# A change to a kernel

A Trainium2 kernel in Tile for eight cores. Each change is traced through the code before it is run; then its result is given, and at the end why.

## The inputs

From the reference program:

~~~python
kernel_name = 'mk_adaln_ffn_d1_seqx_r4_4d2ea3'
~~~

The reference program's inputs, by name, type and shape, before any split over the cores:

~~~text
x: bfloat16 [8, 256, 512]
cond_2048: bfloat16 [8, 512]
L0_cond_W_emb: bfloat16 [512, 1024]
L0_cond_b_emb: bfloat16 [1024]
L0_cond_g_norm: bfloat16 [512]
L0_cond_W_qkv: bfloat16 [512, 1536]
L0_cond_g_q: bfloat16 [32]
L0_cond_g_k: bfloat16 [32]
L0_cond_W_out: bfloat16 [512, 512]
L0_ffn_w1: bfloat16 [1408, 512]
L0_ffn_w2: bfloat16 [512, 1408]
L0_ffn_w3: bfloat16 [1408, 512]
~~~

## The kernel

This version passes the check below.

~~~python
from contextlib import ExitStack
from concourse import mybir
from concourse.kernels.custom_comms.operand import get_peer_info
from concourse.libnrt import ArmIdentity
BF16 = mybir.dt.bfloat16
F16 = mybir.dt.float16
F32 = mybir.dt.float32
I32 = mybir.dt.int32
ALU = mybir.AluOpType
ACT = mybir.ActivationFunctionType
AX = mybir.AxisListType
ENG = mybir.EngineType
CORES = ("core_a", "core_b", "hbm")
GROUPS = [list(range(8))]
MAGIC = 1536.0
NW = 1408 * 512
SAFE_LOGIT = 70.0
PIECES = [(0, slice(0, 256)), (0, slice(256, 512)), (1, slice(0, 256)), (1, slice(256, 512))]
def input_shard_spec():
    return {
        "x": (CORES, None, None),
        "cond_2048": (CORES, None),
        "L0_ffn_w1": (CORES, None),
        "L0_ffn_w2": (CORES, None),
        "L0_ffn_w3": (CORES, None),
    }
def kernel(tc, ins, outs):
    nc = tc.nc
    x_d, cond_d = ins["x"], ins["cond_2048"]
    wemb_d, bemb_d, gn_d = ins["L0_cond_W_emb"], ins["L0_cond_b_emb"], ins["L0_cond_g_norm"]
    wqkv_d, gq_d, gk_d, wout_d = ins["L0_cond_W_qkv"], ins["L0_cond_g_q"], ins["L0_cond_g_k"], ins["L0_cond_W_out"]
    w1_d, w2_d, w3_d = ins["L0_ffn_w1"], ins["L0_ffn_w2"], ins["L0_ffn_w3"]
    out = outs[0]
    logical_pa = {a.logical: a.pa for a in (ArmIdentity(k, n=128) for k in range(128))}
    with ExitStack() as stack, tc.sbuf_pool(name="c", bufs=1) as cp, \
            tc.sbuf_pool(name="wk", bufs=2) as wk, \
            tc.psum_pool(name="pq", bufs=2) as pq, \
            tc.psum_pool(name="ps", bufs=2) as ps, \
            tc.psum_pool(name="pt", bufs=2) as pt, \
            tc.manual_schedule(engines={ENG.PE, ENG.Activation, ENG.DVE}):
        cvec = cp.tile([4, 128], BF16, name="cvec")
        nc.scalar.dma_start(out=cvec[:], in_=cond_d[0].rearrange("(a b) -> a b", b=128))
        x_sb = cp.tile([128, 2, 512], BF16, name="x_sb")
        nc.sync.dma_start(out=x_sb[:], in_=x_d[0].rearrange("(t p) d -> p t d", p=128))
        gvec = cp.tile([12, 128], BF16, name="gvec")
        nc.scalar.dma_start(out=gvec[0:4, :], in_=gn_d[:].rearrange("(a b) -> a b", b=128))
        nc.scalar.dma_start(out=gvec[4:12, :], in_=bemb_d[:].rearrange("(a b) -> a b", b=128))
        wemb = cp.tile([128, 4, 1024], BF16, name="wemb")
        we_r = wemb_d[:, :].rearrange("(b p) c -> p b c", p=128)
        for i in range(2):
            nc.sync.dma_start(out=wemb[:, :, i * 512:(i + 1) * 512], in_=we_r[:, :, i * 512:(i + 1) * 512])
        wqkv = cp.tile([128, 4, 1536], BF16, name="wqkv")
        wq_r = wqkv_d[:, :].rearrange("(b p) c -> p b c", p=128)
        def load_qk(h):
            for c in range(2):
                cs = slice(c * 512 + h * 256, c * 512 + h * 256 + 256)
                nc.sync.dma_start(out=wqkv[:, :, cs], in_=wq_r[:, :, cs])
        w13s = cp.tile([88, 2, 2, 512], BF16, name="w13s")
        w2s = cp.tile([64, 1408], BF16, name="w2s")
        load_qk(0)
        nc.sync.dma_start(out=w13s[:, 0], in_=w1_d[:, :].rearrange("(i p) d -> p i d", p=88))
        nc.sync.dma_start(out=w13s[:, 1], in_=w3_d[:, :].rearrange("(i p) d -> p i d", p=88))
        load_qk(1)
        w2f = cp.tile([128, 704], BF16, name="w2f")
        nc.sync.dma_start(out=w2f[:], in_=w2_d[:, :].flatten().rearrange("(p f) -> p f", p=128))
        nc.sync.dma_start(out=wqkv[:, :, 1024:1536], in_=wq_r[:, :, 1024:1536])
        nc.sync.dma_start(out=w2s[:], in_=w2_d[:, :])
        wout = cp.tile([128, 4, 512], BF16, name="wout")
        nc.sync.dma_start(out=wout[:], in_=wout_d[:, :].rearrange("(b p) c -> p b c", p=128))
        warm = cp.tile([128, 512], BF16, name="warm")
        nc.vector.memset(warm[:], 0.0)
        onesb = cp.tile([128, 128], BF16, name="onesb")
        nc.vector.memset(onesb[:], 1.0)
        ident = cp.tile([128, 128], BF16, name="ident")
        nc.gpsimd.affine_select(out=ident[:], in_=onesb[:], pattern=[[-1, 128]], compare_op=ALU.is_equal,
                                fill=0.0, base=0, channel_multiplier=1)
        qvec = cp.tile([2, 4, 32], BF16, name="qvec")
        nc.gpsimd.dma_start(out=qvec[0:1], in_=gq_d[None, None, :].broadcast_to([1, 4, 32]))
        nc.gpsimd.dma_start(out=qvec[1:2], in_=gk_d[None, None, :].broadcast_to([1, 4, 32]))
        grow = cp.tile([1, 2, 32], BF16, name="grow")
        nc.gpsimd.dma_start(out=grow[:, 0, :], in_=gq_d[None, :])
        nc.gpsimd.dma_start(out=grow[:, 1, :], in_=gk_d[None, :])
        ones = cp.tile([128, 128], F32, name="ones")
        nc.vector.memset(ones[:], 1.0)
        eps6 = cp.tile([128, 1], F32, name="eps6")
        nc.vector.memset(eps6[:], 1e-6)
        magic = cp.tile([128, 1], F32, name="magic")
        nc.vector.memset(magic[:], MAGIC)
        nmagic = cp.tile([128, 1], F32, name="nmagic")
        nc.vector.memset(nmagic[:], -MAGIC)
        ident16 = cp.tile([128, 128], F16, name="ident16")
        nc.gpsimd.tensor_copy(out=ident16[:], in_=ident[:])
        ind = cp.tile([128, 28], BF16, name="ind")
        nc.vector.memset(ind[:], 0.0)
        e128 = cp.tile([128, 4, 32], BF16, name="e128")
        nc.vector.memset(e128[:], 1.0 / 32)
        e4 = cp.tile([128, 4], BF16, name="e4")
        nc.vector.memset(e4[:], 1.0 / 32)
        e5 = cp.tile([128, 4], BF16, name="e5")
        nc.gpsimd.affine_select(out=e5[:], in_=e4[:], pattern=[[-32, 4]], compare_op=ALU.is_ge,
                                fill=0.0, base=0, channel_multiplier=1)
        nc.gpsimd.affine_select(out=ind[:, 12:16], in_=e5[:], pattern=[[32, 4]], compare_op=ALU.is_ge,
                                fill=0.0, base=31, channel_multiplier=-1)
        e6 = cp.tile([128, 4, 32], BF16, name="e6")
        nc.gpsimd.affine_select(out=e6[:], in_=e128[:], pattern=[[-32, 4], [0, 32]], compare_op=ALU.is_ge,
                                fill=0.0, base=0, channel_multiplier=1)
        blk = cp.tile([128, 4, 32], BF16, name="blk")
        nc.gpsimd.affine_select(out=blk[:], in_=e6[:], pattern=[[32, 4], [0, 32]], compare_op=ALU.is_ge,
                                fill=0.0, base=31, channel_multiplier=-1)
        ones_big = cp.tile([16, 512], F16, name="ones_big")
        nc.vector.memset(ones_big[:], 1.0)
        bc = cp.tile([16, 4, 4, 32], F16, name="bc")
        nc.gpsimd.affine_select(out=bc[:].rearrange("p a b c -> p (a b) c"),
                                in_=ones_big[:].rearrange("p (a c) -> p a c", c=32),
                                pattern=[[-1, 16], [0, 32]],
                                compare_op=ALU.is_equal, fill=0.0, base=0, channel_multiplier=1)
        sums = cp.tile([128, 3], F32, name="sums")
        nc.vector.memset(sums[:], 0.0)
        v_sb = cp.tile([128, 2, 16, 33], BF16, name="v_sb")
        nc.gpsimd.memset(v_sb[:, :, :, 32:33], 1.0)
        nc.scalar.preload_act_table_set("natural_log_exp_and_others")
        def keep_warm(n, pool=None, tag="s"):
            w_ps = (pool or ps).tile([128, 512], F32, name="w_ps", tag=tag)
            for _ in range(n):
                nc.tensor.matmul(w_ps[:], lhsT=warm[:, 0:128], rhs=warm[:], start=True, stop=True)
        keep_warm(8)
        ssq = cp.tile([128, 2], F32, name="ssq")
        xr = cp.tile([128, 2, 512], BF16, name="xr")
        xrs = cp.tile([128, 2], F32, name="xrs")
        xln = cp.tile([128, 2], F32, name="xln")
        junk = wk.tile([128, 2, 512], BF16, name="junk", tag="junk")
        nc.scalar.activation(out=junk[:, 0, :], in_=x_sb[:, 0, :], func=ACT.Square, accum_out=ssq[:, 0:1])
        nc.vector.scalar_tensor_tensor(out=junk[:, 1, :], in0=x_sb[:, 1, :], scalar=1.0, in1=x_sb[:, 1, :],
                                       op0=ALU.mult, op1=ALU.mult, accum_out=ssq[:, 1:2])
        nc.scalar.activation(out=xln[:], in_=ssq[:], func=ACT.Ln, scale=1.0 / 512, bias=eps6[:])
        nc.scalar.activation(out=xrs[:], in_=xln[:], func=ACT.Exp, scale=-0.5)
        c_ps = pt.tile([128, 4], BF16, name="c_ps", tag="t")
        nc.tensor.transpose(c_ps[:], cvec[:], ident[0:4, 0:4])
        keep_warm(1)
        cond_b = cp.tile([128, 4], BF16, name="cond_b")
        nc.vector.tensor_copy(out=cond_b[:], in_=c_ps[:])
        xT_ps = [pt.tile([128, 4, 128], BF16, name="xT_ps", tag="t") for _ in range(2)]
        xT = cp.tile([128, 4, 256], BF16, name="xT")
        xnT = cp.tile([128, 4, 256], BF16, name="xnT")
        ss_ps = [pq.tile([128, 4], F32, name="ss_ps", tag="q") for _ in range(2)]
        def matvec(i):
            for c in range(4):
                for b in range(4):
                    nc.tensor.matmul(ss_ps[i][:, c:c + 1],
                                     lhsT=wemb[:, b, i * 512 + c * 128:i * 512 + (c + 1) * 128],
                                     rhs=cond_b[:, b:b + 1], start=b == 0, stop=b == 3)
        def xflip(t):
            nc.vector.tensor_scalar(out=xr[:, t, :], in0=x_sb[:, t, :], scalar1=xrs[:, t:t + 1], scalar2=None,
                                    op0=ALU.mult)
            for b in range(4):
                nc.tensor.transpose(xT_ps[t][:, b, :], xr[:, t, b * 128:(b + 1) * 128], ident[:])
            if t == 0:
                nc.scalar.copy(out=xT[:, :, 0:128], in_=xT_ps[0][:])
        matvec(0)
        keep_warm(1)
        xflip(0)
        xflip(1)
        keep_warm(1)
        matvec(1)
        nc.vector.tensor_copy(out=xT[:, :, 128:256], in_=xT_ps[1][:])
        g_ps = pt.tile([128, 12], BF16, name="g_ps", tag="t")
        nc.tensor.transpose(g_ps[:], gvec[:], ident[0:12, 0:12])
        gb = cp.tile([128, 12], F32, name="gb")
        nc.vector.tensor_copy(out=gb[:], in_=g_ps[:])
        ss = cp.tile([128, 8], F32, name="ss")
        nc.vector.tensor_tensor(out=ss[:, 0:4], in0=ss_ps[0][:], in1=gb[:, 4:8], op=ALU.add)
        nc.vector.tensor_tensor(out=ss[:, 4:8], in0=ss_ps[1][:], in1=gb[:, 8:12], op=ALU.add)
        a_sc = cp.tile([128, 4], F32, name="a_sc")
        nc.vector.scalar_tensor_tensor(out=a_sc[:], in0=ss[:, 0:4], scalar=1.0, in1=gb[:, 0:4],
                                       op0=ALU.add, op1=ALU.mult)
        q_ps = pt.tile([128, 2], BF16, name="q_ps", tag="t")
        nc.tensor.transpose(q_ps[:], qvec[:].rearrange("p a b -> p (a b)"), ident[0:2, 0:2])
        keep_warm(2)
        for b in range(4):
            nc.vector.tensor_scalar(out=xnT[:, b, :], in0=xT[:, b, :], scalar1=a_sc[:, b:b + 1],
                                    scalar2=ss[:, 4 + b:5 + b], op0=ALU.mult, op1=ALU.add)
        gq_b = cp.tile([128, 2], F32, name="gq_b")
        nc.vector.tensor_copy(out=gq_b[:], in_=q_ps[:])
        gqk = cp.tile([128, 1], F32, name="gqk")
        nc.vector.scalar_tensor_tensor(out=gqk[:], in0=gq_b[:, 0:1], scalar=32 ** -0.5, in1=gq_b[:, 1:2],
                                       op0=ALU.mult, op1=ALU.mult)
        gprod = cp.tile([1, 32], F32, name="gprod")
        gmax = cp.tile([1, 1], F32, name="gmax")
        flag = cp.tile([1, 1], I32, name="flag")
        def flag_of():
            nc.vector.tensor_tensor(out=gprod[:], in0=grow[:, 0, :], in1=grow[:, 1, :], op=ALU.mult)
            nc.vector.tensor_reduce(out=gmax[:], in_=gprod[:], axis=AX.X, op=ALU.max, apply_absolute_value=True)
            nc.vector.tensor_scalar(out=flag[:], in0=gmax[:], scalar1=32 ** 0.5, scalar2=SAFE_LOGIT, op0=ALU.mult,
                                    op1=ALU.is_gt)
        def abs_sum(eng, src, col):
            p, n = src.shape
            if eng is nc.scalar:
                junk2 = wk.tile([128, 1024], BF16, name="junk2", tag="junk2")
                nc.scalar.activation(out=junk2[0:p, 0:n], in_=src, func=ACT.Abs, accum_out=sums[0:p, col:col + 1])
            else:
                nc.vector.tensor_reduce(out=sums[0:p, col:col + 1], in_=src, axis=AX.X, op=ALU.add,
                                        apply_absolute_value=True)
        qk_ps, qk_sb, qkn_sb, rms, rstds, pTs, sq_sb, bc_pss = {}, {}, {}, {}, {}, {}, {}, {}
        o_tok = cp.tile([128, 2, 512], BF16, name="o_tok")
        oT = cp.tile([128, 4, 256], BF16, name="oT")
        def proj(g, h):
            if h == 0:
                if g < 2:
                    qk_ps[g] = pq.tile([128, 512], F32, name="qk_ps", tag="q")[:]
                else:
                    qk_ps[g] = pt.tile([128, 512], F32, name="qk_ps2", tag="t")[:]
            for b in range(4):
                nc.tensor.matmul(qk_ps[g][:, h * 256:(h + 1) * 256],
                                 lhsT=wqkv[:, b, h * 512 + g * 128:h * 512 + (g + 1) * 128],
                                 rhs=xnT[:, b, :], start=b == 0, stop=b == 3)
        def evac(g, eng):
            qk_sb[g] = cp.tile([128, 512], BF16, name=f"qk_sb{g}")
            if eng is nc.scalar:
                nc.scalar.copy(out=qk_sb[g][:], in_=qk_ps[g])
            else:
                nc.vector.tensor_copy(out=qk_sb[g][:], in_=qk_ps[g])
        def squares(g, eng):
            sq_sb[g] = wk.tile([128, 512], BF16, name="sq", tag="sq")
            eng.tensor_tensor(out=sq_sb[g][:], in0=qk_sb[g][:], in1=qk_sb[g][:], op=ALU.mult)
        def direct_squares(g):
            sq_sb[g] = wk.tile([128, 512], BF16, name="sq", tag="sq")
            nc.scalar.activation(out=sq_sb[g][:], in_=qk_ps[g], func=ACT.Square)
        def direct_ln(g):
            if g == 0:
                rstds["ms"] = ps.tile([128, 2, 512], F32, name="ms_ps", tag="s")
            ms_ps = rstds["ms"][:, g, :]
            nc.tensor.matmul(ms_ps, lhsT=blk[:].rearrange("p a b -> p (a b)"), rhs=sq_sb[g][:], start=True,
                             stop=True)
            rstds["ln", g] = wk.tile([128, 512], F32, name="dln", tag="dln")
            nc.scalar.activation(out=rstds["ln", g][:], in_=ms_ps, func=ACT.Ln, bias=eps6[:])
        def direct_exp(g):
            rstds["d", g] = wk.tile([128, 512], F32, name="drs", tag="drs")
            nc.scalar.activation(out=rstds["d", g][:], in_=rstds["ln", g][:], func=ACT.Exp, scale=-0.5)
        def sumsq(g):
            if g == 2:
                rms[1] = pt.tile([16, 256], F32, name="rms_ps", tag="t")
            for h in range(2):
                o = 12 - 4 * (2 * h + g % 2)
                nc.tensor.matmul(rms[1][:], lhsT=ind[:, o:o + 16], rhs=sq_sb[g][:, h * 256:(h + 1) * 256],
                                 start=(g == 2 and h == 0), stop=(g == 3 and h == 1))
        def rstd_of(half):
            rln = wk.tile([16, 256], F32, name="rln", tag="rln")
            nc.scalar.activation(out=rln[:], in_=rms[half][:], func=ACT.Ln, bias=eps6[0:16, :])
            rstd = cp.tile([16, 256], F16, name=f"rstd{half}")
            nc.scalar.activation(out=rstd[:], in_=rln[:], func=ACT.Exp, scale=-0.5)
            rstds[half] = rstd
        v_pss = {}
        def vproj(t, bs=(0, 1, 2, 3)):
            if bs[0] == 0:
                v_pss[t] = pt.tile([128, 512], F32, name="v_ps2", tag="t")
            for b in bs:
                nc.tensor.matmul(v_pss[t][:], lhsT=xnT[:, b, t * 128:(t + 1) * 128], rhs=wqkv[:, b, 1024:1536],
                                 start=b == 0, stop=b == 3)
        def vevac(t):
            nc.vector.tensor_copy(out=v_sb[:, t, :, 0:32], in_=v_pss[t][:].rearrange("p (h d) -> p h d", d=32))
        def spread(g):
            bc_ps = pq.tile([128, 512], F32, name="bc_ps", tag="q")
            bc_pss[g] = bc_ps
            for h in range(2):
                nc.tensor.matmul(bc_ps[:, h * 256:(h + 1) * 256],
                                 lhsT=bc[:, 2 * h + g % 2].rearrange("p a b -> p (a b)"), rhs=rstds[g // 2][:],
                                 start=True, stop=True)
        def qknorm(g):
            src, scl = (qk_ps[g], rstds["d", g]) if g < 2 else (qk_sb[g], bc_pss[g])
            qkn = cp.tile([128, 512], BF16, name=f"qkn{g}")
            qkn_sb[g] = qkn
            nc.vector.scalar_tensor_tensor(out=qkn[:, 0:256], in0=src[:, 0:256], scalar=gqk[:, 0:1],
                                           in1=scl[:, 0:256], op0=ALU.mult, op1=ALU.mult)
            nc.vector.tensor_tensor(out=qkn[:, 256:512], in0=src[:, 256:512], in1=scl[:, 256:512], op=ALU.mult)
        def scores(g, pr):
            qkn = qkn_sb[g]
            s_ps = ps.tile([128, 2, 2, 256], F32, name="s_ps", tag="s")
            for kt in range(2):
                for i in range(2):
                    r = 32 * (2 * pr + i)
                    nc.tensor.matmul(s_ps[:, i, kt, :], lhsT=qkn[r:r + 32, 256 + kt * 128:256 + (kt + 1) * 128],
                                     rhs=qkn[r:r + 32, 0:256], start=True, stop=True)
            pT = wk.tile([128, 2, 2, 256], BF16, name="pT", tag="pT", bufs=4)
            nc.scalar.activation(out=pT[:].rearrange("p i k q -> p (i k q)"),
                                 in_=s_ps[:].rearrange("p i k q -> p (i k q)"), func=ACT.Exp)
            for i in range(2):
                for kt in range(2):
                    for t in range(2):
                        pTs[g, 2 * pr + i, kt, t] = pT[:, i, kt, t * 128:(t + 1) * 128]
        def scores2(pr, t):
            s_ps = ps.tile([128, 2, 2, 2, 128], F32, name="s_ps", tag="s")
            for gg in range(2):
                qkn = qkn_sb[2 + gg]
                for kt in range(2):
                    for i in range(2):
                        r = 32 * (2 * pr + i)
                        nc.tensor.matmul(s_ps[:, i, gg, kt, :],
                                         lhsT=qkn[r:r + 32, 256 + kt * 128:256 + (kt + 1) * 128],
                                         rhs=qkn[r:r + 32, t * 128:(t + 1) * 128], start=True, stop=True)
            pT = wk.tile([128, 2, 2, 2, 128], BF16, name="pT2", tag="pT2", bufs=4)
            nc.scalar.activation(out=pT[:].rearrange("p i g k q -> p (i g k q)"),
                                 in_=s_ps[:].rearrange("p i g k q -> p (i g k q)"), func=ACT.Exp)
            for i in range(2):
                for kt in range(2):
                    for gg in range(2):
                        pTs[2 + gg, 2 * pr + i, kt, t] = pT[:, i, gg, kt, :]
        o_pss, oT_pss = {}, {}
        def pv(t, gs, pool, tag):
            o_ps = o_pss[t, gs] = pool.tile([128, len(gs), 4, 33], F32, name="o_ps", tag=tag)
            for k, g in enumerate(gs):
                for j in range(4):
                    for kt in range(2):
                        nc.tensor.matmul(o_ps[:, k, j, 0:33], lhsT=pTs[g, j, kt, t], rhs=v_sb[:, kt, 4 * g + j, :],
                                         start=kt == 0, stop=kt == 1)
        def normalise(t, gs):
            o_ps, n = o_pss[t, gs], len(gs)
            rc = wk.tile([128, n, 4, 1], F32, name=f"rc{n}", tag=f"rc{n}")
            nc.vector.reciprocal(out=rc[:], in_=o_ps[:, :, :, 32:33])
            nc.vector.tensor_tensor(
                out=o_tok[:, t, gs[0] * 128:(gs[-1] + 1) * 128].rearrange("p (j d) -> p j d", d=32),
                in0=o_ps[:, :, :, 0:32].rearrange("p g j d -> p (g j) d"),
                in1=rc[:].rearrange("p g j o -> p (g j) o").broadcast_to([128, 4 * n, 32]), op=ALU.mult)
        def flip(t, gs, eng=None):
            oT_ps = pt.tile([128, len(gs), 128], BF16, name="oT_ps", tag="t")
            for k, g in enumerate(gs):
                nc.tensor.transpose(oT_ps[:, k, :], o_tok[:, t, g * 128:(g + 1) * 128], ident[:])
            dst = oT[:, gs[0]:gs[-1] + 1, t * 128:(t + 1) * 128]
            if eng is nc.scalar:
                nc.scalar.copy(out=dst, in_=oT_ps[:])
            else:
                nc.vector.tensor_copy(out=dst, in_=oT_ps[:])
        def attend_with_max(t, g, j):
            qkn, r = qkn_sb[g], 32 * j
            s_ps = ps.tile([128, 256], F32, name="sm_ps", tag="s")
            nc.tensor.matmul(s_ps[:], lhsT=qkn[r:r + 32, t * 128:(t + 1) * 128], rhs=qkn[r:r + 32, 256:512],
                             start=True, stop=True)
            negm = wk.tile([128, 1], F32, name="negm", tag="negm")
            nc.vector.tensor_reduce(out=negm[:], in_=s_ps[:], axis=AX.X, op=ALU.max, negate=True)
            pm = wk.tile([128, 256], BF16, name="pm", tag="pm")
            nc.scalar.activation(out=pm[:], in_=s_ps[:], func=ACT.Exp, bias=negm[:])
            pm_ps = pt.tile([128, 2, 128], BF16, name="pm_ps", tag="t")
            for kt in range(2):
                nc.tensor.transpose(pm_ps[:, kt, :], pm[:, kt * 128:(kt + 1) * 128], ident[:])
            pmT = wk.tile([128, 2, 128], BF16, name="pmT", tag="pmT")
            nc.vector.tensor_copy(out=pmT[:], in_=pm_ps[:])
            om_ps = pt.tile([128, 33], F32, name="om_ps", tag="t")
            for kt in range(2):
                nc.tensor.matmul(om_ps[:], lhsT=pmT[:, kt, :], rhs=v_sb[:, kt, 4 * g + j, :], start=kt == 0,
                                 stop=kt == 1)
            rcm = wk.tile([128, 1], F32, name="rcm", tag="rcm")
            nc.vector.reciprocal(out=rcm[:], in_=om_ps[:, 32:33])
            nc.vector.tensor_scalar(out=o_tok[:, t, g * 128 + r:g * 128 + r + 32], in0=om_ps[:, 0:32],
                                    scalar1=rcm[:], scalar2=None, op0=ALU.mult)
        pay13 = [cp.tile([128, 2, 4, 88], BF16, name=f"pay13{i}") for i in range(2)]
        pay2 = cp.tile([128, 11, 64], BF16, name="pay2")
        wall13 = [cp.tile([128, 8, 2, 4, 88], BF16, name=f"wall13{i}") for i in range(2)]
        wall2 = cp.tile([128, 8, 11, 64], BF16, name="wall2")
        mean = cp.tile([128, 4], F32, name="mean")
        nmean = cp.tile([128, 4], F32, name="nmean")
        rmean = cp.tile([128, 4], F32, name="rmean")
        every = [cp.tile([128, 8, n], F32, name=f"every{n}") for n in (2, 1)]
        wqs = {}
        def send_sums(i):
            src = sums[:, 0:2] if i == 0 else sums[:, 2:3]
            inc = cc.remote_dma_broadcast_einops(every[i][:], src, remote_sem=cc.sems[3 + i],
                                                 repeat="R p f -> S p R f")
            cc.wait_inc(cc.sems[3 + i], inc, acquire=[every[i][:]])
        def means(i):
            cs = slice(0, 2) if i == 0 else slice(2, 3)
            m_ps = pt.tile([128, 2 - i], F32, name="m_ps", tag="t")
            for r in range(8):
                nc.tensor.matmul(m_ps[:], lhsT=ones[:], rhs=every[i][:, r, :], start=r == 0, stop=r == 7)
            nc.vector.tensor_scalar(out=mean[:, cs], in0=m_ps[:], scalar1=1.0 / NW, scalar2=1e-5, op0=ALU.mult,
                                    op1=ALU.max)
            nc.vector.tensor_scalar(out=nmean[:, cs], in0=mean[:, cs], scalar1=-1.0, scalar2=None, op0=ALU.mult)
            nc.vector.reciprocal(out=rmean[:, cs], in_=mean[:, cs])
        def wquant13(i):
            wcl = wk.tile([88, 2, 512], BF16, name="wcl", tag="wcl")
            wq = wk.tile([88, 2, 512], F16, name="wq", tag="wq")
            for w in range(2):
                nc.vector.tensor_scalar(out=wcl[:, w], in0=w13s[:, w, i], scalar1=mean[0:88, w:w + 1],
                                        scalar2=nmean[0:88, w:w + 1], op0=ALU.min, op1=ALU.max)
                eng = nc.vector if (i, w) == (0, 0) else nc.gpsimd
                eng.tensor_scalar(out=wq[:, w], in0=wcl[:, w], scalar1=rmean[0:88, w:w + 1],
                                        scalar2=MAGIC, op0=ALU.mult, op1=ALU.add)
            wqs[i] = wq
        def wflip13(i, eng):
            wt_ps = pt.tile([128, 2, 4, 88], F16, name="wt_ps", tag="t")
            for w in range(2):
                for b in range(4):
                    nc.tensor.transpose(wt_ps[:, w, b, :], wqs[i][:, w, b * 128:(b + 1) * 128], ident16[0:88, 0:88])
            dst, src = (z[:].rearrange("p w b c -> p (w b c)") for z in (pay13[i], wt_ps))
            if eng is nc.scalar:
                nc.scalar.activation(out=dst, in_=src, func=ACT.Identity, bias=nmagic[:])
            else:
                nc.vector.tensor_scalar(out=dst, in0=src, scalar1=MAGIC, scalar2=None, op0=ALU.subtract)
        def wquant2():
            wcl2 = cp.tile([64, 1408], BF16, name="wcl2")
            wq2 = cp.tile([64, 2, 8, 88], F16, name="wq2")
            nc.vector.tensor_scalar(out=wcl2[:], in0=w2s[:], scalar1=mean[0:64, 2:3], scalar2=nmean[0:64, 2:3],
                                    op0=ALU.min, op1=ALU.max)
            for i in range(2):
                nc.gpsimd.tensor_scalar(out=wq2[:, i], in0=wcl2[:].rearrange("p (r i c) -> p i r c", i=2, c=88)[:, i],
                                        scalar1=rmean[0:64, 2:3], scalar2=MAGIC, op0=ALU.mult, op1=ALU.add)
            wqs[2] = wq2
        def wflip2():
            wt_ps = pt.tile([128, 11, 64], F16, name="wt2_ps", tag="t")
            src = wqs[2][:].rearrange("p i r c -> p (i r c)")
            for j in range(11):
                nc.tensor.transpose(wt_ps[:, j, :], src[:, j * 128:(j + 1) * 128], ident16[0:64, 0:64])
            nc.vector.tensor_scalar(out=pay2[:].rearrange("p j c -> p (j c)"),
                                    in0=wt_ps[:].rearrange("p j c -> p (j c)"), scalar1=MAGIC, scalar2=None,
                                    op0=ALU.subtract)
        walls = (*wall13, wall2)
        def send_weight(cc, k):
            dst, src = walls[k], (*pay13, pay2)[k]
            pat = "p r j c -> p r (j c)" if k == 2 else "p r w b c -> p r (w b c)"
            inc = cc.remote_dma_broadcast_einops(dst[:].rearrange(pat), src[:].rearrange(pat.replace(" r", "")),
                                                 remote_sem=cc.sems[k], repeat="R p f -> S p R f")
            cc.wait_inc(cc.sems[k], inc, acquire=[dst[:]])
        def max_fallback(t):
            with tc.If(unsafe > 0, preferred_fallthrough_block=False):
                for g in range(4):
                    for j in range(4):
                        attend_with_max(t, g, j)
                flip(t, (0, 1, 2, 3))
                for g in range(4):
                    outproj(t, g, again=True)
        fins = [cp.tile([128, cs.stop - cs.start], BF16, name=f"fin{k}") for k, (_, cs) in enumerate(PIECES)]
        st = [dict(), dict()]
        def outproj(t, g, again=False):
            tk = slice(t * 128, (t + 1) * 128)
            if g == 0 and not again:
                st[t]["y"] = pq.tile([128, 512], F32, name="y_ps", tag="q")
            y_ps = st[t]["y"]
            if g == 3:
                nc.tensor.matmul(y_ps[:, 384:512], lhsT=oT[:, 3, tk], rhs=ident[:], start=False, stop=False,
                                 skip_group_check=True)
            nc.tensor.matmul(y_ps[:], lhsT=oT[:, g, tk], rhs=wout[:, g, :], start=g == 0, stop=g == 3)
            if g < 3:
                nc.tensor.matmul(y_ps[:, g * 128:(g + 1) * 128], lhsT=oT[:, g, tk], rhs=ident[:],
                                 start=False, stop=False, skip_group_check=True)
        def yquant(t):
            y_ps = st[t]["y"]
            am = wk.tile([128, 1], F32, name="am", tag="am")
            nc.vector.tensor_reduce(out=am[:], in_=y_ps[:], axis=AX.X, op=ALU.max, apply_absolute_value=True)
            dq = wk.tile([128, 1], F32, name="dq", tag="dq")
            nc.vector.tensor_scalar(out=dq[:], in0=am[:], scalar1=1e-5, scalar2=1.0 / 127, op0=ALU.max, op1=ALU.mult)
            sc = wk.tile([128, 1], F32, name="sc", tag="sc")
            nc.vector.reciprocal(out=sc[:], in_=dq[:])
            yq = wk.tile([128, 512], F16, name="yq", tag="yq")
            half = 0
            nc.scalar.activation(out=yq[:, half:512], in_=y_ps[:, half:512], func=ACT.Identity, scale=sc[:],
                                 bias=magic[:])
            if half:
                nc.vector.tensor_scalar(out=yq[:, 0:half], in0=y_ps[:, 0:half], scalar1=sc[:], scalar2=MAGIC,
                                        op0=ALU.mult, op1=ALU.add)
            c13 = wk.tile([128, 2], F32, name="c13", tag="c13")
            nc.vector.tensor_scalar(out=c13[:], in0=mean[:, 0:2], scalar1=dq[:], scalar2=None, op0=ALU.mult)
            st[t].update(c13=c13, yq=yq)
        def yflip(t):
            yq = st[t]["yq"]
            yT_ps = pt.tile([128, 4, 128], F16, name="yT_ps", tag="t")
            for b in range(4):
                nc.tensor.transpose(yT_ps[:, b, :], yq[:, b * 128:(b + 1) * 128], ident16[:])
            xq = wk.tile([128, 4, 128], BF16, name="xq", tag="xq")
            nc.vector.tensor_scalar(out=xq[:], in0=yT_ps[:], scalar1=MAGIC, scalar2=127.0,
                                    op0=ALU.subtract, op1=ALU.min)
            hh = wk.tile([128, 1408], F32, name="hh", tag="hh")
            hm = wk.tile([128, 4], F32, name="hm", tag="hm")
            st[t].update(xq=xq, hh=hh, hm=hm)
        def up(t, c):
            s = st[t]
            xq = s["xq"]
            rs = slice(4 * (c % 2), 4 * (c % 2) + 4)
            h_ps = ps.tile([128, 2, 512], F32, name="h_ps", tag="s")
            for w in range(2):
                for b in range(4):
                    nc.tensor.matmul(h_ps[:, w, 0:352].rearrange("p (r c) -> p r c", r=4), lhsT=xq[:, b, :],
                                     rhs=wall13[c // 2][:, rs, w, b, :], start=b == 0, stop=b == 3)
            s["h", c] = h_ps
        def up_post(t, c):
            s = st[t]
            c13, hh, hm, h_ps = s["c13"], s["hh"], s["hm"], s["h", c]
            sg = wk.tile([128, 352], F32, name="sg", tag="sg")
            nc.scalar.activation(out=sg[:], in_=h_ps[:, 0, 0:352], func=ACT.Silu, scale=c13[:, 0:1])
            cs = slice(c * 352, (c + 1) * 352)
            nc.vector.tensor_tensor(out=hh[:, cs], in0=h_ps[:, 1, 0:352], in1=sg[:], op=ALU.mult)
            nc.vector.tensor_reduce(out=hm[:, c:c + 1], in_=hh[:, cs], axis=AX.X, op=ALU.max,
                                    apply_absolute_value=True)
        def hquant(t, split):
            s = st[t]
            c13, hh, hm = s["c13"], s["hh"], s["hm"]
            ha = wk.tile([128, 1], F32, name="ha", tag="ha")
            nc.vector.tensor_reduce(out=ha[:], in_=hm[:], axis=AX.X, op=ALU.max)
            hs = wk.tile([128, 1], F32, name="hs", tag="hs")
            nc.vector.tensor_scalar(out=hs[:], in0=ha[:], scalar1=c13[:, 1:2], scalar2=1e-5, op0=ALU.mult, op1=ALU.max)
            hr = wk.tile([128, 1], F32, name="hr", tag="hr")
            nc.vector.reciprocal(out=hr[:], in_=hs[:])
            hf = wk.tile([128, 1], F32, name="hf", tag="hf")
            nc.vector.tensor_scalar(out=hf[:], in0=hr[:], scalar1=127.0, scalar2=c13[:, 1:2], op0=ALU.mult, op1=ALU.mult)
            hq = wk.tile([128, 1408], F16, name="hq", tag="hq")
            nc.scalar.activation(out=hq[:, split:1408], in_=hh[:, split:1408], func=ACT.Identity, scale=hf[:],
                                 bias=magic[:])
            if split:
                nc.vector.tensor_scalar(out=hq[:, 0:split], in0=hh[:, 0:split], scalar1=hf[:], scalar2=MAGIC,
                                        op0=ALU.mult, op1=ALU.add)
            ho = wk.tile([128, 1], F32, name="ho", tag="ho")
            nc.vector.tensor_scalar(out=ho[:], in0=hs[:], scalar1=1.0 / 127, scalar2=mean[:, 2:3],
                                    op0=ALU.mult, op1=ALU.mult)
            hT = wk.tile([128, 11, 128], BF16, name="hT", tag="hT")
            s.update(hq=hq, ho=ho, hT=hT)
        def hflip(t, lo, hi):
            hq, hT = st[t]["hq"], st[t]["hT"]
            hT_ps = pt.tile([128, 4, 128], F16, name="hT_ps", tag="t")
            for j in range(lo, hi):
                nc.tensor.transpose(hT_ps[:, j - lo, :], hq[:, j * 128:(j + 1) * 128], ident16[:])
            nc.vector.tensor_scalar(out=hT[:, lo:hi, :], in0=hT_ps[:, 0:hi - lo, :], scalar1=MAGIC,
                                    scalar2=127.0, op0=ALU.subtract, op1=ALU.min)
        def down(t, lo, hi, cs=slice(0, 512)):
            if lo == 0:
                st[t]["o2", cs.start] = pq.tile([128, 512], F32, name="o2_ps", tag="q")
            rs = slice(cs.start // 64, cs.stop // 64)
            for j in range(lo, hi):
                nc.tensor.matmul(st[t]["o2", cs.start][:, cs].rearrange("p (r c) -> p r c", c=64),
                                 lhsT=st[t]["hT"][:, j, :], rhs=wall2[:, rs, j, :], start=j == 0, stop=j == 10)
        def finish(k):
            t, cs = PIECES[k]
            nc.vector.scalar_tensor_tensor(out=fins[k][:], in0=st[t]["o2", cs.start][:, cs], scalar=st[t]["ho"][:],
                                           in1=x_sb[:, t, cs], op0=ALU.mult, op1=ALU.add)
        cc = stack.enter_context(tc.collective(
            replica_groups=GROUPS, shared_outs=[w[:] for w in (*walls, *every)], sems=5))
        proj(0, 0)
        proj(0, 1)
        direct_squares(0)
        proj(1, 0)
        direct_ln(0)
        proj(1, 1)
        abs_sum(nc.vector, w13s[:, 0].rearrange("p i d -> p (i d)"), 0)
        abs_sum(nc.vector, w13s[:, 1].rearrange("p i d -> p (i d)"), 1)
        send_sums(0)
        direct_squares(1)
        direct_exp(0)
        proj(2, 0)
        proj(2, 1)
        evac(2, nc.vector)
        direct_ln(1)
        direct_exp(1)
        qknorm(0)
        proj(3, 0)
        proj(3, 1)
        scores(0, 0)
        squares(2, nc.vector)
        evac(3, nc.vector)
        squares(3, nc.vector)
        qknorm(1)
        sumsq(2)
        sumsq(3)
        rstd_of(1)
        scores(0, 1)
        abs_sum(nc.vector, w2f[:], 2)
        send_sums(1)
        means(0)
        vproj(0, (0, 1))
        scores(1, 0)
        spread(2)
        spread(3)
        qknorm(2)
        qknorm(3)
        vproj(0, (2, 3))
        scores(1, 1)
        vproj(1, (0, 1))
        vevac(0)
        flag_of()
        wquant13(0)
        scores2(0, 0)
        vproj(1, (2, 3))
        vevac(1)
        pv(0, (0, 1), pt, "t")
        scores2(1, 0)
        normalise(0, (0, 1))
        wflip13(0, nc.vector)
        send_weight(cc, 0)
        unsafe = nc.values_load_multi_w_load_instructions(
            flag[0:1, 0:1], engines=[ENG.PE, ENG.Activation, ENG.DVE], min_val=0, max_val=1)[1][0]
        keep_warm(1, pq, "q")
        pv(1, (0, 1), pq, "q")
        wquant13(1)
        normalise(1, (0, 1))
        scores2(0, 1)
        flip(0, (0, 1))
        pv(0, (2, 3), pt, "t")
        scores2(1, 1)
        normalise(0, (2, 3))
        outproj(0, 0)
        outproj(0, 1)
        flip(0, (2, 3))
        outproj(0, 2)
        outproj(0, 3)
        max_fallback(0)
        pv(1, (2, 3), ps, "s")
        yquant(0)
        nc.scalar.preload_act_table_set("silu_and_others")
        wflip13(1, nc.vector)
        send_weight(cc, 1)
        normalise(1, (2, 3))
        flip(1, (0, 1, 2, 3))
        yflip(0)
        for g in range(4):
            outproj(1, g)
        max_fallback(1)
        up(0, 0)
        means(1)
        wquant2()
        yquant(1)
        up_post(0, 0)
        up(0, 1)
        yflip(1)
        up_post(0, 1)
        up(0, 2)
        up_post(0, 2)
        wflip2()
        send_weight(cc, 2)
        stack.close()
        up(0, 3)
        up_post(0, 3)
        up(1, 0)
        up_post(1, 0)
        hquant(0, 704)
        up(1, 1)
        hflip(0, 0, 4)
        up_post(1, 1)
        up(1, 2)
        hflip(0, 4, 8)
        hflip(0, 8, 11)
        up_post(1, 2)
        up(1, 3)
        up_post(1, 3)
        down(0, 0, 11, PIECES[0][1])
        hquant(1, 896)
        finish(0)
        down(0, 0, 11, PIECES[1][1])
        hflip(1, 0, 4)
        hflip(1, 4, 8)
        finish(1)
        down(1, 0, 4, PIECES[2][1])
        hflip(1, 8, 11)
        down(1, 4, 11, PIECES[2][1])
        finish(2)
        down(1, 0, 11, PIECES[3][1])
        finish(3)
        gats = [cp.tile([128, 8, cs.stop - cs.start], BF16, name=f"gat{k}") for k, (_, cs) in enumerate(PIECES)]
        with tc.collective(replica_groups=GROUPS, shared_outs=[g[:] for g in gats], sems=len(PIECES)) as cc:
            for arm in tc.SwitchCoreId([ENG.Pool, ENG.SP], n=128):
                rank = arm.logical % 8
                base = arm.logical - rank
                root = logical_pa[base]
                if rank == 0:
                    cc.wait_entry_barrier(synchronizes=[g[:] for g in gats])
                for k, (t, cs) in enumerate(PIECES):
                    if rank:
                        peer = get_peer_info(arm.pa, root)
                        cc.remote_dma(gats[k][:, rank, :], fins[k][:], remote_sem=cc.sems[k], pid=peer.peer_pid,
                                      routing_id=peer.peer_routing_id, dma_engine_mask=peer.peer_dma_mask)
                    else:
                        ot = out[:, t * 128:(t + 1) * 128, cs].rearrange("r p d -> p r d")
                        nc.sync.dma_start(out=ot[:, 0, :], in_=fins[k][:])
                        inc = sum(get_peer_info(logical_pa[base + r], root).peer_dma_mask.bit_count()
                                  for r in range(1, 8))
                        cc.wait_inc(cc.sems[k], inc, acquire=[gats[k][:]])
                        nc.sync.dma_start(out=ot[:, 1:8, :], in_=gats[k][:, 1:8, :])
~~~

## The check

Each version is built for the chip and then run in the instruction-level simulator with its race detector on. The run must end, and the outputs must be finite and agree with the reference within bounds. A version can fail by a data race, a semaphore race, a deadlock, NaN or inf, wrong values, a read of memory that it has not written, or a refusal by the build. The simulator fills memory that was never written with NaN and refuses most reads of bytes that still belong to an earlier tile. Tile gives a tile its slot at its first write; tiles of one tag take their slots in the order in which the code first writes them, while other ready work may be reordered; a deadlock over slots is found when the kernel is built.

## Change 1, to the kernel above

~~~diff
--- before.py
+++ after.py
@@ -15,6 +15,7 @@
 MAGIC = 1536.0
 NW = 1408 * 512
 SAFE_LOGIT = 70.0
+CHUNKS = [(0, 0, 4, 0), (0, 4, 4, 352), (1, 0, 5, 704), (1, 5, 3, 1144)]
 PIECES = [(0, slice(0, 256)), (0, slice(256, 512)), (1, slice(0, 256)), (1, slice(256, 512))]
 def input_shard_spec():
     return {
@@ -252,14 +253,14 @@
         v_pss = {}
         def vproj(t, bs=(0, 1, 2, 3)):
             if bs[0] == 0:
-                v_pss[t] = pt.tile([128, 512], F32, name="v_ps2", tag="t")
+                v_pss[t] = (pt if t else pq).tile([128, 512], F32, name="v_ps2", tag="t" if t else "q")
             for b in bs:
                 nc.tensor.matmul(v_pss[t][:], lhsT=xnT[:, b, t * 128:(t + 1) * 128], rhs=wqkv[:, b, 1024:1536],
                                  start=b == 0, stop=b == 3)
         def vevac(t):
             nc.vector.tensor_copy(out=v_sb[:, t, :, 0:32], in_=v_pss[t][:].rearrange("p (h d) -> p h d", d=32))
         def spread(g):
-            bc_ps = pq.tile([128, 512], F32, name="bc_ps", tag="q")
+            bc_ps = (pq if g == 2 else pt).tile([128, 512], F32, name="bc_ps", tag="q" if g == 2 else "t")
             bc_pss[g] = bc_ps
             for h in range(2):
                 nc.tensor.matmul(bc_ps[:, h * 256:(h + 1) * 256],
@@ -331,7 +332,7 @@
                 nc.vector.tensor_copy(out=dst, in_=oT_ps[:])
         def attend_with_max(t, g, j):
             qkn, r = qkn_sb[g], 32 * j
-            s_ps = ps.tile([128, 256], F32, name="sm_ps", tag="s")
+            s_ps = (ps if t else pq).tile([128, 256], F32, name="sm_ps", tag="s" if t else "q")
             nc.tensor.matmul(s_ps[:], lhsT=qkn[r:r + 32, t * 128:(t + 1) * 128], rhs=qkn[r:r + 32, 256:512],
                              start=True, stop=True)
             negm = wk.tile([128, 1], F32, name="negm", tag="negm")
@@ -341,16 +342,13 @@
             pm_ps = pt.tile([128, 2, 128], BF16, name="pm_ps", tag="t")
             for kt in range(2):
                 nc.tensor.transpose(pm_ps[:, kt, :], pm[:, kt * 128:(kt + 1) * 128], ident[:])
-            pmT = wk.tile([128, 2, 128], BF16, name="pmT", tag="pmT")
-            nc.vector.tensor_copy(out=pmT[:], in_=pm_ps[:])
-            om_ps = pt.tile([128, 33], F32, name="om_ps", tag="t")
             for kt in range(2):
-                nc.tensor.matmul(om_ps[:], lhsT=pmT[:, kt, :], rhs=v_sb[:, kt, 4 * g + j, :], start=kt == 0,
-                                 stop=kt == 1)
-            rcm = wk.tile([128, 1], F32, name="rcm", tag="rcm")
-            nc.vector.reciprocal(out=rcm[:], in_=om_ps[:, 32:33])
-            nc.vector.tensor_scalar(out=o_tok[:, t, g * 128 + r:g * 128 + r + 32], in0=om_ps[:, 0:32],
-                                    scalar1=rcm[:], scalar2=None, op0=ALU.mult)
+                nc.vector.tensor_copy(out=pTs[g, j, kt, t], in_=pm_ps[:, kt, :])
+        def max_fallback(t):
+            with tc.If(unsafe > 0, preferred_fallthrough_block=False):
+                for g in range(4):
+                    for j in range(4):
+                        attend_with_max(t, g, j)
         pay13 = [cp.tile([128, 2, 4, 88], BF16, name=f"pay13{i}") for i in range(2)]
         pay2 = cp.tile([128, 11, 64], BF16, name="pay2")
         wall13 = [cp.tile([128, 8, 2, 4, 88], BF16, name=f"wall13{i}") for i in range(2)]
@@ -367,10 +365,10 @@
             cc.wait_inc(cc.sems[3 + i], inc, acquire=[every[i][:]])
         def means(i):
             cs = slice(0, 2) if i == 0 else slice(2, 3)
-            m_ps = pt.tile([128, 2 - i], F32, name="m_ps", tag="t")
-            for r in range(8):
-                nc.tensor.matmul(m_ps[:], lhsT=ones[:], rhs=every[i][:, r, :], start=r == 0, stop=r == 7)
-            nc.vector.tensor_scalar(out=mean[:, cs], in0=m_ps[:], scalar1=1.0 / NW, scalar2=1e-5, op0=ALU.mult,
+            m_ps = pt.tile([128, 8, 2 - i], F32, name="m_ps", tag="t")
+            nc.tensor.matmul(m_ps[:], lhsT=ones[:], rhs=every[i][:], start=True, stop=True)
+            nc.vector.tensor_reduce(out=mean[:, cs], in_=m_ps[:].rearrange("p r f -> p f r"), axis=AX.X, op=ALU.add)
+            nc.vector.tensor_scalar(out=mean[:, cs], in0=mean[:, cs], scalar1=1.0 / NW, scalar2=1e-5, op0=ALU.mult,
                                     op1=ALU.max)
             nc.vector.tensor_scalar(out=nmean[:, cs], in0=mean[:, cs], scalar1=-1.0, scalar2=None, op0=ALU.mult)
             nc.vector.reciprocal(out=rmean[:, cs], in_=mean[:, cs])
@@ -418,19 +416,11 @@
             inc = cc.remote_dma_broadcast_einops(dst[:].rearrange(pat), src[:].rearrange(pat.replace(" r", "")),
                                                  remote_sem=cc.sems[k], repeat="R p f -> S p R f")
             cc.wait_inc(cc.sems[k], inc, acquire=[dst[:]])
-        def max_fallback(t):
-            with tc.If(unsafe > 0, preferred_fallthrough_block=False):
-                for g in range(4):
-                    for j in range(4):
-                        attend_with_max(t, g, j)
-                flip(t, (0, 1, 2, 3))
-                for g in range(4):
-                    outproj(t, g, again=True)
         fins = [cp.tile([128, cs.stop - cs.start], BF16, name=f"fin{k}") for k, (_, cs) in enumerate(PIECES)]
         st = [dict(), dict()]
-        def outproj(t, g, again=False):
+        def outproj(t, g):
             tk = slice(t * 128, (t + 1) * 128)
-            if g == 0 and not again:
+            if g == 0:
                 st[t]["y"] = pq.tile([128, 512], F32, name="y_ps", tag="q")
             y_ps = st[t]["y"]
             if g == 3:
@@ -457,7 +447,11 @@
                                         op0=ALU.mult, op1=ALU.add)
             c13 = wk.tile([128, 2], F32, name="c13", tag="c13")
             nc.vector.tensor_scalar(out=c13[:], in0=mean[:, 0:2], scalar1=dq[:], scalar2=None, op0=ALU.mult)
-            st[t].update(c13=c13, yq=yq)
+            floor = wk.tile([128, 2], F32, name="floor", tag="floor")
+            nc.vector.reciprocal(out=floor[:, 0:1], in_=c13[:, 1:2])
+            nc.vector.tensor_scalar(out=floor[:, 1:2], in0=floor[:, 0:1], scalar1=1e-5 / 127, scalar2=None,
+                                    op0=ALU.mult)
+            st[t].update(c13=c13, yq=yq, floor=floor)
         def yflip(t):
             yq = st[t]["yq"]
             yT_ps = pt.tile([128, 4, 128], F16, name="yT_ps", tag="t")
@@ -466,39 +460,40 @@
             xq = wk.tile([128, 4, 128], BF16, name="xq", tag="xq")
             nc.vector.tensor_scalar(out=xq[:], in0=yT_ps[:], scalar1=MAGIC, scalar2=127.0,
                                     op0=ALU.subtract, op1=ALU.min)
-            hh = wk.tile([128, 1408], F32, name="hh", tag="hh")
+            hh = wk.tile([128, 1409], F32, name="hh", tag="hh")
             hm = wk.tile([128, 4], F32, name="hm", tag="hm")
             st[t].update(xq=xq, hh=hh, hm=hm)
         def up(t, c):
             s = st[t]
             xq = s["xq"]
-            rs = slice(4 * (c % 2), 4 * (c % 2) + 4)
+            half, r0, nr, _ = CHUNKS[c]
             h_ps = ps.tile([128, 2, 512], F32, name="h_ps", tag="s")
             for w in range(2):
                 for b in range(4):
-                    nc.tensor.matmul(h_ps[:, w, 0:352].rearrange("p (r c) -> p r c", r=4), lhsT=xq[:, b, :],
-                                     rhs=wall13[c // 2][:, rs, w, b, :], start=b == 0, stop=b == 3)
+                    nc.tensor.matmul(h_ps[:, w, 0:88 * nr].rearrange("p (r c) -> p r c", r=nr), lhsT=xq[:, b, :],
+                                     rhs=wall13[half][:, r0:r0 + nr, w, b, :], start=b == 0, stop=b == 3)
             s["h", c] = h_ps
         def up_post(t, c):
             s = st[t]
             c13, hh, hm, h_ps = s["c13"], s["hh"], s["hm"], s["h", c]
-            sg = wk.tile([128, 352], F32, name="sg", tag="sg")
-            nc.scalar.activation(out=sg[:], in_=h_ps[:, 0, 0:352], func=ACT.Silu, scale=c13[:, 0:1])
-            cs = slice(c * 352, (c + 1) * 352)
-            nc.vector.tensor_tensor(out=hh[:, cs], in0=h_ps[:, 1, 0:352], in1=sg[:], op=ALU.mult)
-            nc.vector.tensor_reduce(out=hm[:, c:c + 1], in_=hh[:, cs], axis=AX.X, op=ALU.max,
+            _, _, nr, lo = CHUNKS[c]
+            n = 88 * nr
+            sg = wk.tile([128, 440], F32, name="sg", tag="sg")
+            nc.scalar.activation(out=sg[:, 0:n], in_=h_ps[:, 0, 0:n], func=ACT.Silu, scale=c13[:, 0:1])
+            nc.vector.tensor_tensor(out=hh[:, lo:lo + n], in0=h_ps[:, 1, 0:n], in1=sg[:, 0:n], op=ALU.mult)
+            last = c == 3
+            nc.vector.tensor_reduce(out=hm[:, c:c + 1], in_=hh[:, lo:lo + n + last], axis=AX.X, op=ALU.max,
                                     apply_absolute_value=True)
+            if c == 2:
+                nc.vector.tensor_reduce(out=hh[:, 1408:1409], in_=hm[:, 0:3], axis=AX.X, op=ALU.max)
         def hquant(t, split):
             s = st[t]
             c13, hh, hm = s["c13"], s["hh"], s["hm"]
-            ha = wk.tile([128, 1], F32, name="ha", tag="ha")
-            nc.vector.tensor_reduce(out=ha[:], in_=hm[:], axis=AX.X, op=ALU.max)
-            hs = wk.tile([128, 1], F32, name="hs", tag="hs")
-            nc.vector.tensor_scalar(out=hs[:], in0=ha[:], scalar1=c13[:, 1:2], scalar2=1e-5, op0=ALU.mult, op1=ALU.max)
-            hr = wk.tile([128, 1], F32, name="hr", tag="hr")
-            nc.vector.reciprocal(out=hr[:], in_=hs[:])
+            hd = wk.tile([128, 1], F32, name="hd", tag="hd")
+            nc.vector.tensor_scalar(out=hd[:], in0=hm[:, 3:4], scalar1=1.0 / 127, scalar2=s["floor"][:, 1:2],
+                                    op0=ALU.mult, op1=ALU.max)
             hf = wk.tile([128, 1], F32, name="hf", tag="hf")
-            nc.vector.tensor_scalar(out=hf[:], in0=hr[:], scalar1=127.0, scalar2=c13[:, 1:2], op0=ALU.mult, op1=ALU.mult)
+            nc.vector.reciprocal(out=hf[:], in_=hd[:])
             hq = wk.tile([128, 1408], F16, name="hq", tag="hq")
             nc.scalar.activation(out=hq[:, split:1408], in_=hh[:, split:1408], func=ACT.Identity, scale=hf[:],
                                  bias=magic[:])
@@ -506,7 +501,7 @@
                 nc.vector.tensor_scalar(out=hq[:, 0:split], in0=hh[:, 0:split], scalar1=hf[:], scalar2=MAGIC,
                                         op0=ALU.mult, op1=ALU.add)
             ho = wk.tile([128, 1], F32, name="ho", tag="ho")
-            nc.vector.tensor_scalar(out=ho[:], in0=hs[:], scalar1=1.0 / 127, scalar2=mean[:, 2:3],
+            nc.vector.tensor_scalar(out=ho[:], in0=hd[:], scalar1=c13[:, 1:2], scalar2=mean[:, 2:3],
                                     op0=ALU.mult, op1=ALU.mult)
             hT = wk.tile([128, 11, 128], BF16, name="hT", tag="hT")
             s.update(hq=hq, ho=ho, hT=hT)
@@ -549,92 +544,93 @@
         qknorm(0)
         proj(3, 0)
         proj(3, 1)
+        direct_squares(3)
         scores(0, 0)
         squares(2, nc.vector)
         evac(3, nc.vector)
-        squares(3, nc.vector)
-        qknorm(1)
+        vproj(0, (0, 1))
         sumsq(2)
         sumsq(3)
         rstd_of(1)
         scores(0, 1)
+        qknorm(1)
+        flag_of()
         abs_sum(nc.vector, w2f[:], 2)
         send_sums(1)
+        vproj(0, (2, 3))
         means(0)
-        vproj(0, (0, 1))
         scores(1, 0)
         spread(2)
         spread(3)
         qknorm(2)
         qknorm(3)
-        vproj(0, (2, 3))
+        vproj(1, (0, 1))
         scores(1, 1)
-        vproj(1, (0, 1))
+        vproj(1, (2, 3))
+        keep_warm(1, pq, "q")
         vevac(0)
-        flag_of()
+        scores2(0, 0)
+        vevac(1)
         wquant13(0)
-        scores2(0, 0)
-        vproj(1, (2, 3))
-        vevac(1)
-        pv(0, (0, 1), pt, "t")
         scores2(1, 0)
-        normalise(0, (0, 1))
-        wflip13(0, nc.vector)
-        send_weight(cc, 0)
+        keep_warm(2, pq, "q")
+        scores2(0, 1)
         unsafe = nc.values_load_multi_w_load_instructions(
             flag[0:1, 0:1], engines=[ENG.PE, ENG.Activation, ENG.DVE], min_val=0, max_val=1)[1][0]
-        keep_warm(1, pq, "q")
-        pv(1, (0, 1), pq, "q")
-        wquant13(1)
-        normalise(1, (0, 1))
-        scores2(0, 1)
-        flip(0, (0, 1))
+        max_fallback(0)
+        pv(0, (0, 1), pt, "t")
+        normalise(0, (0, 1))
         pv(0, (2, 3), pt, "t")
         scores2(1, 1)
         normalise(0, (2, 3))
+        flip(0, (0, 1))
+        wflip13(0, nc.vector)
+        send_weight(cc, 0)
         outproj(0, 0)
         outproj(0, 1)
         flip(0, (2, 3))
+        wquant13(1)
         outproj(0, 2)
         outproj(0, 3)
-        max_fallback(0)
+        max_fallback(1)
+        pv(1, (0, 1), pq, "q")
         pv(1, (2, 3), ps, "s")
         yquant(0)
         nc.scalar.preload_act_table_set("silu_and_others")
+        normalise(1, (0, 1))
+        normalise(1, (2, 3))
+        flip(1, (0, 1, 2, 3))
         wflip13(1, nc.vector)
         send_weight(cc, 1)
-        normalise(1, (2, 3))
-        flip(1, (0, 1, 2, 3))
         yflip(0)
-        for g in range(4):
-            outproj(1, g)
-        max_fallback(1)
         up(0, 0)
         means(1)
         wquant2()
+        for g in range(4):
+            outproj(1, g)
+        up(0, 1)
+        up_post(0, 0)
         yquant(1)
-        up_post(0, 0)
-        up(0, 1)
+        up_post(0, 1)
         yflip(1)
-        up_post(0, 1)
         up(0, 2)
         up_post(0, 2)
+        up(0, 3)
+        up_post(0, 3)
+        up(1, 0)
         wflip2()
         send_weight(cc, 2)
         stack.close()
-        up(0, 3)
-        up_post(0, 3)
-        up(1, 0)
         up_post(1, 0)
-        hquant(0, 704)
+        hquant(0, 0)
         up(1, 1)
-        hflip(0, 0, 4)
         up_post(1, 1)
         up(1, 2)
+        hflip(0, 0, 4)
+        up_post(1, 2)
+        up(1, 3)
         hflip(0, 4, 8)
         hflip(0, 8, 11)
-        up_post(1, 2)
-        up(1, 3)
         up_post(1, 3)
         down(0, 0, 11, PIECES[0][1])
         hquant(1, 896)
~~~

### Trace

**Step 1. Hunks in the diff's order.**
- `CHUNKS` is added: (half, r0, nr, offset) for four unequal hidden chunks.
- `vproj`: the t=0 tile moves from `pt`/"t" to `pq`/"q".
- `spread`: g=3 moves from "q" to "t".
- `attend_with_max`: scores go to "q" for t=0. The private PV and normalise are removed, and the transposed probabilities are copied into `pTs`.
- `max_fallback` moves up and keeps only the attention loop; the `again` flag goes.
- `means`: one fp32 matmul into [128, 8, 2-i], then a reduce over r.
- `yquant`: new `floor` [128, 2].
- `yflip`, `up`, `up_post`, `hquant`: `hh` gains column 1408, `sg` becomes 440 wide, and `hd` replaces `ha`, `hs` and `hr`.
- Schedule: many calls are reordered, `direct_squares(3)` replaces `squares(3)`, two `keep_warm` calls use "q", and `hquant(0, 0)` replaces a split of 704.

**Step 2. Do the chunks cover the hidden axis?** Widths are 88·4=352, 352, 88·5=440 and 88·3=264; offsets are 0, 352, 704 and 1144, and 1144+264=1408. Chunk 2 reads `wall13[1][:, 0:5]` and chunk 3 reads `[:, 5:8]`. The column index stays half·704 + r·88 + c, which is the (i r c) order that `wq2` builds. The output `h_ps[:, w, 0:440]` is 1760 bytes, inside one 2 KiB bank. Coverage is exact.

**Step 3. Is `hh[:, 1408:1409]` written before it is read?** For c=0, 1, 2 the reduce writes `hm[:, c]`. At c=2, `out=hh[:, 1408:1409], in_=hm[:, 0:3]` writes the extra column. At c=3 the slice is 1144:1144+264+True = 1144:1409, so `hm[:, 3:4]` is the maximum over all 1408 columns. Both token tiles run c in the order 0, 1, 2, 3 on DVE. The quantiser reads only columns below 1408.

**Step 4. Is the `hquant` algebra unchanged?** Let c = `c13[:, 1]`. The old code had hs = max(ha·c, 1e-5) and hf = 127c/hs. Now `floor[:, 1]` = 1e-5/(127c), hd = max(ha/127, 1e-5/(127c)) = hs/(127c), and hf = 1/hd, the same value. `ho` = hd·c·mean2 = hs/127·mean2, also the same. The smallest c is about 7.9e-8·1e-5 ≈ 8e-13, whose reciprocal, about 1.3e12, is finite. With split=0, `hq[:, 0:1408]` comes entirely from ACT and the DVE branch is skipped, so no column is missed.

**Step 5. `means`.** The operand `every[0]` is [128, 8, 2], 16 moving columns, and `every[1]` gives 8. The output m_ps [128, 8, 2-i] matches. The reduce reads "p f r" along X into [128, 2-i], all in fp32. Summing partitions first and ranks second gives the same total. The scaling then runs in place on `mean`, with the dependency tracked. One PSUM input per DVE instruction is legal.

**Step 6. Tag "q", two slots.** The order is ss0, ss1, qk0, qk1, v(0), bc(2), warm, warm, sixteen `sm_ps`, y(0), o(1,(0,1)), y(1), then the o2 tiles.
- v(0) needs qk0 free: `qknorm(0)` is its last reader and precedes `squares(2)` on DVE.
- bc(2) needs qk1 free: `qknorm(1)` now sits after `scores(0, 1)`, but before `spread(2)`.
- Could `keep_warm(1, pq, "q")`, written before `vevac(0)`, stall PE for ever? `qknorm(2)` releases bc(2), and `vevac(0)` needs only `vproj(0, (2, 3))`, earlier on PE. Neither release waits on the warm matmul, so no cycle forms.
- In the t=0 fallback no y tile is live yet.
- o(1,(0,1)) takes the slot beside y(0). y(1) follows `yquant(0)` and `normalise(1, (0, 1))`.

**Step 7. Tag "t", two slots.** From qk2 on, the order is qk2, qk3, rms, m(0), bc(3), v(1), the fallback's pm tiles, o(0,(0,1)), o(0,(2,3)), flip, wt(0), flip, pm tiles, flip(1), wt(1), yT(0), m(1), yT(1), wt2, hT tiles. rms follows `evac(2)`; m(0) follows `evac(3)` and `direct_squares(3)`. bc(3) and v(1) take the slots freed by the Ln of `rstd_of(1)` and the reduce of `means(0)`. The pm tiles and both o tiles follow `qknorm(3)` and `vevac(1)`. `flip(0, (0, 1))` follows `normalise(0, (0, 1))`, and `wflip13(0)` follows `normalise(0, (2, 3))`. Every release stands earlier in code than its claimant.

**Step 8. Tag "s".** Each score tile is freed by its exp. For t=1 the fallback uses "s" after `scores2(1, 1)`. `pv(1, (2, 3), ps, "s")` is freed by `normalise(1, (2, 3))` before `up(0, 0)`. `up(0, 1)` precedes `up_post(0, 0)`, so two tiles are live, which fits; `up(0, 2)` follows both posts.

**Step 9. Tag "sq".** First writes now run sq0, sq1, sq3 (ACT), sq2 (DVE). sq3 waits for the matmul of `direct_ln(0)`, sq2 for that of `direct_ln(1)`; both precede. `sumsq(2)` still starts the group and `sumsq(3)` stops it.

**Step 10. Does the fallback find its `pTs` entries, in the right orientation?** At `max_fallback(0)`, g=0, 1 come from four `scores` calls, and g=2, 3 at t=0 from `scores2(0, 0)` and `(1, 0)`. At `max_fallback(1)`, `scores2(0, 1)` and `(1, 1)` have run. `pm` is [q, k], and its transpose [k, q] matches `pTs`, whose blocks are [128, 128] bf16. The row sum comes from the ones column of `v_sb`, so an unnormalised `pm` suits. The PV reads follow each If. The `pT` and `pT2` tags have four buffers for four tiles each, so nothing is recycled. Exp runs before the silu preload.

**Step 11. Flag and engines.** `flag_of()` precedes the register load, and `unsafe` is assigned before the first `max_fallback`. The If body uses PE, ACT and DVE only, the three that load the flag.

**Step 12. Cross-core order.** Sums 0, sums 1, weight 0, weight 1 and weight 2 are sent in the old order. `means(0)` follows both sum sends. `up(0, 0)` needs weight 0, and `up(0, 2)` needs weight 1, sent before it on every core. `wflip2` comes after `up(1, 0)`, which needs only weight 0; weight 2 is first read in `down`, after `stack.close()`. No core waits on a send that lies behind the same wait.

**Step 13. Space and operands.** `sg` and `hh` grow by under 1 KiB over two buffers, while `pmT` frees 512 bytes and small tiles go; growth is small. `hd` takes an immediate and an fp32 pointer, and `ho` two fp32 pointers, which share a dtype as the Trainium skill's page "DVE: scalar operands, raw-bit mode, write accounting and state across instructions" requires.

**Step 14. Weighing.** No fault was found. The riskiest new access is the read of `hh[:, 1408:1409]`, closed by the c == 2 reduce. Next is the early "q" claim by `keep_warm`, closed by `qknorm(2)`, which waits on nothing behind it. The remaining doubt is in builder handling of slots around the two Ifs. The forecast is that the version should pass.

Verdict before the run: it passes the check (chance of passing: 86 in 100).

### Result

The version passed the check.

## Why change 1 passed

A near version deadlocked:

~~~text
concourse.bass_interp.DeadlockException: Deadlock detected!
Tile sm_ps_765 (needed by I-764, BassTileConditionalBlock from kernel.py::348) is waiting for a slot of tag 'q' of pool 'pq' (bufs=2); only 1 of that tag's slots is held (by y_ps_745), but this control-flow block can't start until as many are free as its body uses.
If the tiles on a line above must be live at the same time, raise bufs= for their tag or give some of them another tag.
Core 0, ins I-942, InstMatmult from kernel.py::314 deadlocked waiting for instruction I-774, InstTensorCopy from kernel.py::346 to complete in instruction I-942
[cut]
~~~

From that version to this one (the hunks that bear on the fault; 3 others are left out):

~~~diff
--- before.py
+++ after.py
@@ -333,5 +333,5 @@
         def attend_with_max(t, g, j):
             qkn, r = qkn_sb[g], 32 * j
-            s_ps = pq.tile([128, 256], F32, name="sm_ps", tag="q")
+            s_ps = (ps if t else pq).tile([128, 256], F32, name="sm_ps", tag="s" if t else "q")
             nc.tensor.matmul(s_ps[:], lhsT=qkn[r:r + 32, t * 128:(t + 1) * 128], rhs=qkn[r:r + 32, 256:512],
                              start=True, stop=True)
~~~

The easiest place to break was the second fallback. `max_fallback(1)` now stands after `outproj(0, 0)` to `outproj(0, 3)` but before `yquant(0)`, so `y_ps` of token tile 0 still holds one of the two "q" slots when the If begins.

The message gives the rule: a control-flow block "can't start until as many are free as its body uses". The near version allocated `sm_ps` from `pq`, tag "q", for both t. Its body therefore asked for two "q" slots while `y_ps_745` held one. The reader that would release `y_ps`, `yquant(0)`, is written after the block. The message shows a matmul at the block's far side waiting on I-774, the copy into `pTs` from inside the block; that this matmul is a PV matmul after the If is likely.

Here `s_ps = (ps if t else pq).tile(...)` sends the t=1 scores to tag "s". All score tiles of `ps` have their exp earlier in the code, and `pv(1, (2, 3), ps, "s")` comes after the block, so both "s" slots can become free. For t=0 the tag "q" is safe because `outproj(0, 0)` comes later, and `bc_ps`, `v_ps2` and the warm tiles have their last uses before the block. The passing kernel used "s" for both t.

On a chip. No chip run of this version is shown, and a pass in the simulator leaves that open.

The trace in hindsight. The forecast was right. Steps 6 and 8 decided it: "In the t=0 fallback no y tile is live yet" and "For t=1 the fallback uses "s" after `scores2(1, 1)`". Neither states the block rule from the message, that here, for the tag of `sm_ps`, as many slots as the body uses must be free at its start; step 6 never says that y(0) is live across `max_fallback(1)`, so the reason for the tag choice is only half closed.

Step 9 holds: in code order `direct_squares(3)` and `squares(2, nc.vector)` follow the matmuls of `direct_ln(0)` and `direct_ln(1)`. Step 13 miscounts in "`pmT` frees 512 bytes": that is one buffer, and `wk` has two, so 1 KiB is freed; the verdict does not turn on it.

Step 14 ranked `hh[:, 1408:1409]` as riskiest, where the If's slots were. The pass settles its doubt about slots around the two Ifs.

To carry over. When an If block with pool tiles is moved across the write of a long-lived tile, list the tiles live at its start and check, per tag from which the body allocates tiles, that as many slots can be free as the body uses without any release written after the block.
